# A change to a kernel

A Trainium2 kernel in Tile for eight cores. Each change is traced through the code before it is run; then its result is given, and at the end why.

## The inputs

From the reference program:

~~~python
kernel_name = 'mk_seq_preln_d1_jaxref_r8_76c04f'
_drawn_inputs = setup_float32
def setup_float32(seed: int=0):
    np.random.seed(seed)
    _w = jnp.asarray
    def _L0_attn_setup():
        import jax, jax.numpy as jnp
        import numpy as np
        D_MODEL = 128
        H = 16
        DH = D_MODEL // H
        WIN = 7
        PAD = WIN // 2
        B, L = (2, 512)
        key = jax.random.key(0)
        ks = jax.random.split(key, 12)
        s = lambda k, shape: jax.random.normal(k, shape, dtype=jnp.float32) * 0.02
        return {'x': jax.random.normal(ks[0], (B, L, D_MODEL), dtype=jnp.float32), 'wq': s(ks[1], (D_MODEL, D_MODEL)), 'wk': s(ks[2], (D_MODEL, D_MODEL)), 'wv': s(ks[3], (D_MODEL, D_MODEL)), 'wo': s(ks[4], (D_MODEL, D_MODEL)), 'bo': s(ks[5], (D_MODEL,)), 'cw1': s(ks[6], (H, 32, 1)), 'cb1': s(ks[7], (H, 32)), 'cw2': s(ks[8], (H, 32, 32)), 'cb2': s(ks[9], (H, 32)), 'cw3': s(ks[10], (H, 1, 32)), 'cb3': s(ks[11], (H, 1))}
    _L0_attn_in = _L0_attn_setup()
    def _L0_ffn_setup():
        import jax, jax.numpy as jnp
        import numpy as np
        HIDDEN = 128
        FFN = 512
        NUM_EXPERTS = 8
        TOP_K = 2
        BATCH, SEQ = (2, 256)
        key = jax.random.key(0)
        ks = jax.random.split(key, 6)
        s_h = 1.0 / np.sqrt(HIDDEN)
        s_f = 1.0 / np.sqrt(FFN)
        return {'hidden_states': jax.random.normal(ks[0], (BATCH, SEQ, HIDDEN), jnp.float32), 'gate_w': jax.random.uniform(ks[1], (HIDDEN, NUM_EXPERTS), jnp.float32, -s_h, s_h), 'gate_b': jax.random.uniform(ks[2], (NUM_EXPERTS,), jnp.float32, -s_h, s_h), 'w1': jax.random.uniform(ks[3], (NUM_EXPERTS, HIDDEN, FFN), jnp.float32, -s_h, s_h), 'w3': jax.random.uniform(ks[4], (NUM_EXPERTS, HIDDEN, FFN), jnp.float32, -s_h, s_h), 'w2': jax.random.uniform(ks[5], (NUM_EXPERTS, FFN, HIDDEN), jnp.float32, -s_f, s_f)}
    _L0_ffn_in = _L0_ffn_setup()
    _d = {'L0_attn_x': _L0_attn_in['x'], 'L0_attn_wq': _L0_attn_in['wq'], 'L0_attn_wk': _L0_attn_in['wk'], 'L0_attn_wv': _L0_attn_in['wv'], 'L0_attn_wo': _L0_attn_in['wo'], 'L0_attn_bo': _L0_attn_in['bo'], 'L0_attn_cw1': _L0_attn_in['cw1'], 'L0_attn_cb1': _L0_attn_in['cb1'], 'L0_attn_cw2': _L0_attn_in['cw2'], 'L0_attn_cb2': _L0_attn_in['cb2'], 'L0_attn_cw3': _L0_attn_in['cw3'], 'L0_attn_cb3': _L0_attn_in['cb3'], 'L0_ffn_gate_w': _L0_ffn_in['gate_w'], 'L0_ffn_gate_b': _L0_ffn_in['gate_b'], 'L0_ffn_w1': _L0_ffn_in['w1'], 'L0_ffn_w3': _L0_ffn_in['w3'], 'L0_ffn_w2': _L0_ffn_in['w2']}
    _x0 = _d['L0_attn_x']
    _d['L0_attn_x'] = jax.random.normal(jax.random.fold_in(jax.random.key(0), 1), (4, 1024, 128), dtype=_x0.dtype)
    del _x0
    return _d
def setup_float32(seed=0):
    import zlib
    import numpy as np
    out = dict(_drawn_inputs(seed))
    spreads = {}
    factors = {'L0_attn_wq': 8.0,
     'L0_attn_wk': 8.0,
     'L0_attn_wv': 2.694,
     'L0_attn_cw1': 64.0,
     'L0_attn_cb1': 64.0,
     'L0_attn_cw2': 64.0,
     'L0_attn_cb2': 64.0,
     'L0_attn_cw3': 64.0,
     'L0_ffn_gate_b': 3.245,
     'L0_attn_cb3': 8.0}
    for name, (base, spread) in spreads.items():
        noise = np.random.default_rng([zlib.crc32(name.encode()), seed]).standard_normal(out[name].shape)
        drawn = base * np.exp(spread * noise) if base else spread * noise
        out[name] = jnp.asarray(drawn.astype(out[name].dtype))
    for name, factor in factors.items():
        out[name] = (out[name] * factor).astype(out[name].dtype)
    return out
def setup_inputs():
    return {k: jnp.asarray(v).astype(jnp.bfloat16) for k, v in setup_float32(0).items()}
~~~

## The kernel

This version passes the check below.

~~~python
from concourse import mybir
import concourse.bass as bass
from concourse.ap import AP
from concourse.libnrt import CoreAddress, get_dma_mask_from_physical, logical_to_physical_core_id
F32 = mybir.dt.float32
BF = mybir.dt.bfloat16
U32 = mybir.dt.uint32
ALU = mybir.AluOpType
ACTF = mybir.ActivationFunctionType
AX = mybir.AxisListType
ET = mybir.EngineType
P = 128
D = 128
H = 16
W = 7
T = 512
NE = 8
FF = 512
EPS = 1e-5
def input_shard_spec():
    return {"L0_attn_x": (("core_a", "core_b"), None, None)}
def win(tile_ap, start, n):
    base = tile_ap[:, start:start + n]
    return AP(base.tensor, base.offset, [list(base.ap[0]), [1, W], [1, n]])
def bc(ap, axis, n):
    a = ap.unsqueeze(axis)
    s = list(a.shape)
    s[axis] = n
    return a.to_broadcast(s)
def kernel(tc, ins, outs):
    nc = tc.nc
    out = outs[0]
    I = {k.replace("L0_attn_", "").replace("L0_ffn_", "f_"): v[(slice(None),) * len(v.shape)] for k, v in ins.items()}
    x = I["x"]
    V, S, G, PE, SP = nc.vector, nc.scalar, nc.gpsimd, nc.tensor, nc.sync
    from contextlib import ExitStack
    with ExitStack() as es:
        cst = es.enter_context(tc.sbuf_pool(name="cst", bufs=1))
        wk = es.enter_context(tc.sbuf_pool(name="wk", bufs=2))
        hp = es.enter_context(tc.sbuf_pool(name="hp", bufs=4))
        ps = es.enter_context(tc.tile_pool(name="ps", bufs=1, space=bass.MemoryType.PSUM))
        def sb(shape, dt, name):
            return cst.tile(shape, dt, name=name)
        def bank(b, shape, dt=F32):
            return ps.tile(shape, dt, name="bank%d" % b, tag="bank%d" % b)
        half = SP.partition_id() % 2
        halfv = V.partition_id() % 2
        hmask = sb([6, 2], F32, "hmask")
        V.memset(hmask[:], 1.0)
        G.affine_select(out=hmask[:, 0:1], in_=hmask[:, 0:1], pattern=[[0, 1]], compare_op=ALU.is_ge, fill=0.0, base=-3, channel_multiplier=1)
        G.affine_select(out=hmask[:, 1:2], in_=hmask[:, 1:2], pattern=[[0, 1]], compare_op=ALU.is_ge, fill=0.0, base=2, channel_multiplier=-1)
        xs = sb([P, 2, 2, D], BF, "xs")
        xr = x[0, bass.ds(half * T, T), :].rearrange("(c p j) d -> c p (j d)", p=P, c=2)
        xh = sb([6, D], BF, "xh")
        wn = sb([P, 4, D], BF, "wn")
        cw2s = sb([P, 4, 32], BF, "cw2s")
        cw1s = sb([P, 4], BF, "cw1s")
        cb1s = sb([P, 4], BF, "cb1s")
        cb2s = sb([P, 4], BF, "cb2s")
        cw3s = sb([P, 4], BF, "cw3s")
        cb3s = sb([1, H], BF, "cb3s")
        bob = sb([1, D], BF, "bob")
        gws = sb([P, NE], BF, "gws")
        gbs = sb([1, NE], BF, "gbs")
        w1s = sb([P, NE, FF], BF, "w1s")
        w3s = sb([P, NE, FF], BF, "w3s")
        w2s = sb([P, NE, 4, D], BF, "w2s")
        with nc.allow_non_contiguous_dma(reason="tiny"):
            S.dma_start(out=cw1s[:], in_=I["cw1"].rearrange("(t h) j o -> (h j) (t o)", h=4))
            S.dma_start(out=cb1s[:], in_=I["cb1"].rearrange("(t h) j -> (h j) t", h=4))
            S.dma_start(out=cw2s[:], in_=I["cw2"].rearrange("(t h) j i -> (h j) t i", h=4))
        for i, k in enumerate(("wq", "wk", "wv")):
            S.dma_start(out=wn[:, i], in_=I[k][:, :])
        for c in range(2):
            SP.dma_start(out=xs[:, c].rearrange("p j d -> p (j d)"), in_=xr[c])
        SP.dma_start(out=xh[:], in_=x[0, 509:515, :])
        with nc.allow_non_contiguous_dma(reason="tiny"):
            SP.dma_start(out=cb2s[:], in_=I["cb2"].rearrange("(t h) j -> (h j) t", h=4))
            SP.dma_start(out=cw3s[:], in_=I["cw3"].rearrange("(t h) o i -> (h i) (t o)", h=4))
        SP.dma_start(out=cb3s[:], in_=I["cb3"].rearrange("h o -> o h"))
        SP.dma_start(out=wn[:, 3], in_=I["wo"][:, :])
        for e0, e1 in ((0, 2), (2, 4), (4, 6), (6, 8)):
            SP.dma_start(out=w1s[:, e0:e1], in_=I["f_w1"][e0:e1].rearrange("e d f -> d e f"))
            SP.dma_start(out=w3s[:, e0:e1], in_=I["f_w3"][e0:e1].rearrange("e d f -> d e f"))
            SP.dma_start(out=w2s[:, e0:e1].rearrange("p e c d -> p e (c d)"),
                         in_=I["f_w2"][e0:e1].rearrange("e (p c) d -> p e (c d)", c=4))
        def stats(dst, src, rows=P):
            st = wk.tile([P, 6], F32, name="lnst", bufs=4)
            V.bn_stats(st[:rows], src)
            V.bn_aggr(dst, st[:rows])
        def rstd(mv, n):
            rs = wk.tile([P, n], F32, name="lnrs%d" % n)
            G.tensor_scalar(rs[:], mv[:, :, 1], EPS, 1.0, ALU.add, ALU.mult)
            G.tensor_tensor(rs[:], rs[:], mhalf[:, 0:n], ALU.pow)
            return rs
        B = {}
        def lnapply(dst, src, mv, rs):
            return V.tensor_scalar(dst, src, mv, rs, ALU.subtract, ALU.mult)
        g1 = sb([P, 4, W], F32, "g1")
        h1c = sb([P, 4, W], BF, "h1c")
        g2 = sb([P, 4, W], F32, "g2")
        h2c = sb([P, 4, W], F32, "h2c")
        warm = sb([P, 1], F32, "warm")
        cw3m = sb([P, 4, 4], BF, "cw3m")
        gm = sb([P, W, 4, 4], BF, "gm")
        cmx = sb([P, H], F32, "cmx")
        cz = sb([P, W, H], F32, "cz")
        csum = sb([P, H], F32, "csum")
        conn2 = sb([P, 2, W, H], BF, "conn2")
        wT = sb([P, 4, D], BF, "wT")
        xnT = sb([P, T + 6], BF, "xnT")
        qT = sb([P, T], BF, "qT")
        kT = sb([P, T + 6], BF, "kT")
        vT = sb([P, T + 6], BF, "vT")
        xnh = sb([6, D], BF, "xnh")
        xn1 = [sb([P, 2, D], BF, "xn1%d" % c) for c in range(2)]
        utri = sb([P, P], BF, "utri")
        io8 = sb([P, NE], F32, "io8")
        io1 = sb([P, P, 4], BF, "io1")
        every = sb([P, 8, 2, 2, D], BF, "every")
        cc = es.enter_context(tc.collective(replica_groups=[list(range(8))], shared_outs=[every[:]], sems=2))
        of = out.rearrange("b s d -> (b s) d").rearrange("(r c p j) d -> c p r (j d)", p=P, r=8, c=2)
        def p_xn1(c):
            for j in range(2):
                lnapply(xn1[c][:, j], xs[:, c, j], mv1[:, 2 * c + j, 0:1], B["rs1", c][:, j:j + 1])
        def p_pt(c, b):
            B["p", c] = bank(b, [P, 2, P], BF)
            for j in range(2):
                PE.transpose(B["p", c][:, j], xn1[c][:, j], idb[:])
        def p_xnT(c, eng):
            eng(xnT[:, 3 + c * 256:3 + (c + 1) * 256].rearrange("d (p j) -> d j p", j=2), B["p", c][:])
        def p_mm(i, c, b):
            o, n = (3 + c * 256, 256) if i == 0 else (c * 262, 262 - c * 6)
            B["m", i, c] = bank(b, [P, n])
            PE.matmul(B["m", i, c][:], lhsT=wT[:, i], rhs=xnT[:, o:o + n], start=True, stop=True)
        def p_ev(i, c, eng):
            o, n = (c * 256, 256) if i == 0 else (c * 262, 262 - c * 6)
            eng((qT, kT, vT)[i][:, o:o + n], B["m", i, c][:])
        def pair(shape, dt, name):
            return [sb(shape, dt, "%s%d" % (name, c)) for c in range(2)]
        prod, ee, u2, fw = pair([P, W, 256], BF, "prod"), pair([P, 2, W, H], BF, "ee"), pair([P, 2, 2, W * H], BF, "u2"), pair([P, 2, W, H], BF, "fw")
        mx, z, den = pair([P, 2, H], F32, "mx"), pair([P, 2, W, H], F32, "z"), pair([P, 2, H], F32, "den")
        fwT, prod2 = pair([W * H, 256], BF, "fwT"), pair([P, W, 256], BF, "prod2")
        x2, xn2, xn2T, mv2 = pair([P, 2, D], F32, "x2"), pair([P, 2, D], BF, "xn2"), pair([P, 256], BF, "xn2T"), pair([P, 2, 2], F32, "mv2")
        m8, i8, oh, sel = pair([P, 2, 8], F32, "m8"), pair([P, 2, 8], U32, "i8"), pair([P, 2, 2, NE], BF, "oh"), pair([P, 2, NE], BF, "sel")
        posm, Gt, Ct = pair([P, 2, NE], BF, "posm"), pair([P, 2, 2, P, 4], BF, "Gt"), pair([P, 2, 2, P, 4], BF, "Ct")
        owt = pair([P, 2, 2, NE], F32, "owt")
        dl, th, ww, cw = pair([P, 2], F32, "dl"), pair([P, 2], F32, "th"), pair([P, 2, 2], F32, "ww"), pair([P, 2, NE], BF, "cw")
        xg, ysb, CT, mines = pair([P, NE, P], BF, "xg"), pair([P, NE, P], BF, "ysb"), pair([P, 2, NE, P], BF, "CT"), pair([P, 2, D], BF, "mine")
        def warm_pe(n, b, N=4):
            w_ = bank(b, [P, 4, P])
            for _ in range(n):
                PE.matmul(w_[:, 0:N], lhsT=ones[:], rhs=bc(ones[:], 1, N), start=True, stop=True)
        def s_prod(c, h, eng=V):
            t = c * 256 + h[0]
            n = h[1] - h[0]
            eng.tensor_tensor(prod[c][:, :, h[0]:h[1]], bc(qT[:, t:t + n], 1, W), win(kT, t, n), ALU.mult)
        def s_sc(c, j, b):
            if j == 0:
                B["sc", c] = bank(b, [P, 2, W, H])
            for w in range(W):
                PE.matmul(B["sc", c][:, j, w], lhsT=prod[c][:, w, j * P:(j + 1) * P], rhs=hB[:], start=True, stop=True)
        def s_mx(c):
            V.tensor_reduce(mx[c][:], B["sc", c][:].rearrange("p j w h -> p j h w"), AX.X, ALU.max)
        def s_z(c):
            V.tensor_tensor(z[c][:], B["sc", c][:], bc(mx[c][:], 2, W), ALU.subtract)
        def s_ee(c):
            S.activation(ee[c][:], z[c][:], ACTF.Exp, scale=float(8.0 ** -0.5))
        def s_u2(c):
            V.tensor_tensor(u2[c][:], bc(ee[c][:].rearrange("p j w h -> p j (w h)"), 1, 2), bc(conn2[:].rearrange("p k w h -> p k (w h)"), 2, 2), ALU.mult)
        def s_den(c):
            V.tensor_reduce(den[c][:], u2[c][:, 1].rearrange("p j (w h) -> p j h w", w=W), AX.X, ALU.add)
        def s_rec(c):
            V.reciprocal(den[c][:], den[c][:])
        def s_fw(c):
            V.tensor_tensor(fw[c][:], u2[c][:, 0].rearrange("p j (w h) -> p j w h", w=W), bc(den[c][:], 2, W), ALU.mult)
        def s_pft(c, b):
            B["pft", c] = bank(b, [W * H, 2, P], BF)
            for j in range(2):
                PE.transpose(B["pft", c][:, j], fw[c][:, j].rearrange("p w h -> p (w h)"), idb[:])
        def s_fwT(c):
            S.copy(fwT[c][:], B["pft", c][:].rearrange("q j p -> q (j p)"))
        def s_pa(c, b):
            B["pa", c] = bank(b, [P, 2, D])
            for j in range(2):
                PE.matmul(B["pa", c][:, j], lhsT=idb[:], rhs=xs[:, c, j], start=(j == 0), stop=False, skip_group_check=True)
                PE.matmul(B["pa", c][:, j], lhsT=ones[0:1, :], rhs=bob[:], start=False, stop=False, skip_group_check=True)
        def s_pf(c, g, b):
            B["pf", c, g] = bank(b, [P, 2, 256])
            for w in range(2 * g, min(2 * g + 2, W)):
                PE.matmul(B["pf", c, g][:, w - 2 * g], lhsT=esel[:, w], rhs=fwT[c][:], start=True, stop=True)
        def s_fx(c, g):
            n = min(2, W - 2 * g)
            fx = hp.tile([P, 2, 256], BF, name="fx")
            S.copy(fx[:, 0:n], B["pf", c, g][:, 0:n])
            B["pf", c, g] = fx
        def s_p2(c, g):
            n = min(2, W - 2 * g)
            V.tensor_tensor(prod2[c][:, 2 * g:2 * g + n], B["pf", c, g][:, 0:n], win(vT, c * 256, 256)[:, 2 * g:2 * g + n], ALU.mult)
        def s_proj(c, g, last=False):
            ws = range(2 * g, min(2 * g + 2, W))
            for w in ws:
                for j in range(2):
                    PE.matmul(B["pa", c][:, j], lhsT=prod2[c][:, w].rearrange("d (p j) -> d j p", j=2)[:, j], rhs=wT[:, 3], start=False, stop=(last and w == ws[-1]), skip_group_check=True)
        def s_stats(c):
            sts = [wk.tile([P, 6], F32, name="lnst", bufs=4) for _ in range(2)]
            for j in range(2):
                V.bn_stats(sts[j][:], B["pa", c][:, j])
            for j in range(2):
                V.bn_aggr(mv2[c][:, j], sts[j][:])
        def s_rstd(c):
            B["rs", c] = rstd(mv2[c], 2)
        def s_apply(c):
            for j in range(2):
                lnapply(xn2[c][:, j], B["pa", c][:, j], mv2[c][:, j, 0:1], B["rs", c][:, j:j + 1])
        def s_x2(c):
            S.copy(x2[c][:], B["pa", c][:])
        def s_pt(c, b):
            B["pt", c] = bank(b, [P, 2, P], BF)
            for j in range(2):
                PE.transpose(B["pt", c][:, j], xn2[c][:, j], idb[:])
        def s_xn2T(c):
            S.copy(xn2T[c][:], B["pt", c][:].rearrange("d j p -> d (j p)"))
        def s_pgb(c, b):
            B["pg", c] = bank(b, [P, 2, NE])
            PE.matmul(B["pg", c][:], lhsT=ones[0:1, :], rhs=bc(gbs[:], 1, 2), start=True, stop=False, skip_group_check=True)
        def s_pg(c):
            for j in range(2):
                PE.matmul(B["pg", c][:, j], lhsT=xn2T[c][:, j * P:(j + 1) * P], rhs=gws[:], start=False, stop=True, skip_group_check=True)
        def s_top(c):
            for j in range(2):
                V.max(m8[c][:, j], B["pg", c][:, j])
            for j in range(2):
                V.max_index(i8[c][:, j], m8[c][:, j], B["pg", c][:, j])
        def s_oh(c):
            V.tensor_tensor(oh[c][:], bc(bc(io8[:], 1, 2), 1, 2), bc(i8[c][:, :, 0:2].rearrange("p j k -> p k j"), 3, NE), ALU.is_equal)
        def s_sel(c):
            V.tensor_tensor(sel[c][:], oh[c][:, 0], oh[c][:, 1], ALU.add)
        def s_pp(c, b):
            pp = B["pp", c] = bank(b, [P, 2, NE])
            for l, j, i in ((utri, 0, 0), (ones, 1, 0), (utri, 1, 1)):
                for k in range(2):
                    PE.matmul(pp[:, j], lhsT=l[:], rhs=oh[c][:, k, i], start=(i == 0 and k == 0), stop=(i == j and k == 1))
        def s_posm(c):
            V.tensor_tensor(posm[c][:], B["pp", c][:], sel[c][:], ALU.mult)
        def s_G(c, q):
            V.tensor_tensor(Gt[c][:, q], bc(io1[:], 1, 2), bc(posm[c][:, :, 4 * q:4 * q + 4], 2, P), ALU.is_equal)
        def s_gw(c):
            G.tensor_tensor(dl[c][:], m8[c][:, :, 0], m8[c][:, :, 1], ALU.subtract)
            S.activation(th[c][:], dl[c][:], ACTF.Tanh, scale=0.5)
            G.tensor_scalar(ww[c][:, 0], th[c][:], 0.5, 0.5, ALU.mult, ALU.add)
            G.tensor_scalar(ww[c][:, 1], th[c][:], -0.5, 0.5, ALU.mult, ALU.add)
            G.tensor_tensor(owt[c][:], oh[c][:], bc(ww[c][:], 3, NE), ALU.mult)
            G.tensor_tensor(cw[c][:], owt[c][:, 0], owt[c][:, 1], ALU.add)
        def s_C(c, q):
            for j in range(2):
                G.tensor_tensor(Ct[c][:, q, j], Gt[c][:, q, j], bc(cw[c][:, j, 4 * q:4 * q + 4], 1, P), ALU.mult)
        def s_px(c, q, b):
            B["px", c, q] = bank(b, [P, P, 4])
            for j in range(2):
                PE.matmul(B["px", c, q][:], lhsT=xn2[c][:, j], rhs=Gt[c][:, q, j], start=(j == 0), stop=(j == 1))
        def s_xg(c, q):
            S.copy(xg[c][:, 4 * q:4 * q + 4], B["px", c, q][:].rearrange("d s e -> d e s"))
        def s_pct(c, q, b):
            B["pct", c, q] = bank(b, [P, 2, 4, P], BF)
            for e in range(4):
                for j in range(2):
                    PE.transpose(B["pct", c, q][:, j, e], Ct[c][:, q, j, :, e], idb[:])
        def s_CT(c, q, j, eng=None):
            (eng or S.copy)(CT[c][:, j, 4 * q:4 * q + 4], B["pct", c, q][:, j])
        def m_up(k):
            c, e = k // NE, k % NE
            p1 = B["p1", k] = bank(k % 2, [P, 4, P])
            p3 = B["p3", k] = bank(2 + k % 2, [P, 4, P])
            for f in range(4):
                PE.matmul(p1[:, f], lhsT=w1s[:, e].rearrange("d (p c) -> d c p", c=4)[:, f], rhs=xg[c][:, e], start=True, stop=True)
            for f in range(4):
                PE.matmul(p3[:, f], lhsT=w3s[:, e].rearrange("d (p c) -> d c p", c=4)[:, f], rhs=xg[c][:, e], start=True, stop=True)
        def m_s1(k):
            B["s1", k] = hp.tile([P, 4, P], BF, name="s1")
            S.activation(B["s1", k][:], B["p1", k][:], ACTF.Silu)
        def m_hh(k):
            B["hh", k] = hp.tile([P, 4, P], BF, name="hh")
            V.tensor_tensor(B["hh", k][:], B["s1", k][:], B["p3", k][:], ALU.mult)
        def m_down(k, b):
            c, e = k // NE, k % NE
            if e % 4 == 0:
                B["ys", k // 4] = bank(b, [P, 4, P])
            for f in range(4):
                PE.matmul(B["ys", k // 4][:, e % 4], lhsT=B["hh", k][:, f], rhs=w2s[:, e, f], start=(f == 0), stop=(f == 3))
        def s_ysb(c, e0, e1):
            S.copy(ysb[c][:, e0:e1], B["ys", 2 * c + e0 // 4][:, e0 % 4:(e1 - 1) % 4 + 1])
        def s_yp(c, b):
            B["yp", c] = bank(b, [P, 2, D])
        def s_scat(c, e0, e1):
            for e in range(e0, e1):
                for j in range(2):
                    PE.matmul(B["yp", c][:, j], lhsT=CT[c][:, j, e], rhs=ysb[c][:, e], start=(e == 0 and j == 0), stop=(e == NE - 1), skip_group_check=True)
        def s_mine(c):
            V.tensor_tensor(mines[c][:], B["yp", c][:], x2[c][:], ALU.add)
        ordered = dict(engines={ET.PE, ET.Activation, ET.DVE, ET.Pool})
        def send(c):
            mine = mines[c]
            for arm in tc.SwitchCoreId([ET.Pool, ET.SP], n=128):
                r = arm.logical % 8
                base = arm.logical - r
                dst = logical_to_physical_core_id(base, 0)
                if r == 0:
                    if c == 0:
                        cc.wait_entry_barrier(synchronizes=[every[:]])
                    G.tensor_copy(every[:, 0, c], mine[:])
                    tot = sum(bin(get_dma_mask_from_physical(logical_to_physical_core_id(base + q, 0), dst)).count("1") for q in range(1, 8))
                    cc.wait_inc(cc.sems[c], tot, acquire=[every[:, :, c]])
                    SP.dma_start(out=of[c], in_=every[:, :, c].rearrange("p r j d -> p r (j d)"))
                else:
                    me = logical_to_physical_core_id(arm.logical, 0)
                    pa_ = CoreAddress.from_physical(dst)
                    cc.remote_dma(every[:, r, c], mine[:], remote_sem=cc.sems[c], pid=pa_.pnc, routing_id=pa_.rid,
                                  dma_engine_mask=get_dma_mask_from_physical(me, dst))
        A_, V_ = S.copy, V.tensor_copy
        with tc.manual_schedule(**ordered):
            ones = sb([P, P], BF, "ones")
            V.memset(ones[:], 1.0)
            esel = sb([W * H, W, P], BF, "esel")
            V.memset(esel[:].rearrange("q w d -> q (w d)"), 1.0)
            idb = sb([P, P], BF, "idb")
            G.affine_select(out=idb[:], in_=ones[:], pattern=[[-1, P]], compare_op=ALU.is_equal, fill=0.0, base=0, channel_multiplier=1)
            posi = sb([P, P], mybir.dt.int32, "posi")
            G.iota(posi[:], pattern=[[1, P]], base=0, channel_multiplier=0)
            tl = sb([P, 1], F32, "tl")
            S.activation(tl[:], ones[:, 0:1], ACTF.Gelu)
            mhalf = sb([P, 5], F32, "mhalf")
            V.memset(mhalf[:], -0.5)
            G.affine_select(out=esel[:].rearrange("q w (h d) -> q w h d", d=8), in_=esel[:].rearrange("q w (h d) -> q w h d", d=8),
                            pattern=[[-16, W], [-1, H], [0, 8]], compare_op=ALU.is_equal, fill=0.0, base=0, channel_multiplier=1)
            hB = sb([P, H], BF, "hB")
            G.affine_select(out=hB[:], in_=ones[:, 0:H], pattern=[[-8, H]], compare_op=ALU.is_ge, fill=0.0, base=0, channel_multiplier=1)
            G.affine_select(out=hB[:], in_=hB[:], pattern=[[8, H]], compare_op=ALU.is_ge, fill=0.0, base=7, channel_multiplier=-1)
            m4 = sb([P, 4], BF, "m4")
            pos = sb([P, W], F32, "pos")
            hI = sb([6, 6], BF, "hI")
            bd = sb([P, 4, P], BF, "bd")
            V.memset(bd[:].rearrange("p a b -> p (a b)"), 0.0)
            mv1 = sb([P, 5, 2], F32, "mv1")
            V.memset(mv1[:], 1.0)
            V.tensor_scalar(pos[:], posi[:, 0:W], 1.0 / 6.0, None, ALU.mult)
            V.tensor_scalar(hI[:], idb[0:6, 0:6], hmask[:, bass.ds(halfv, 1)], None, ALU.mult)
            warm_pe(7, 4)
            st1 = [wk.tile([P, 6], F32, name="st1", bufs=5) for _ in range(5)]
            for j in range(2):
                V.bn_stats(st1[j][:], xs[:, 0, j])
            for j in range(2):
                V.bn_aggr(mv1[:, j], st1[j][:])
            B["rs1", 0] = rstd(mv1[:, 0:2], 2)
            for j in range(2):
                V.bn_stats(st1[2 + j][:], xs[:, 1, j])
            V.bn_stats(st1[4][0:6], xh[:])
            for j in range(2):
                V.bn_aggr(mv1[:, 2 + j], st1[2 + j][:])
            V.bn_aggr(mv1[0:6, 4], st1[4][0:6])
            B["rs1", 1] = rstd(mv1[:, 2:5], 3)
            pw = bank(5, [P, 3, D], BF)
            for i in range(3):
                PE.transpose(pw[:, i], wn[:, i], idb[:])
            V.tensor_tensor(g1[:], bc(cw1s[:], 2, W), bc(pos[:], 1, 4), ALU.mult)
            V.tensor_tensor(g1[:], g1[:], bc(cb1s[:], 2, W), ALU.add)
            S.activation(h1c[:], g1[:], ACTF.Gelu)
            p_xn1(0)
            for h in range(4):
                r = slice(32 * h, 32 * h + 32)
                V.transpose(out=bd[r, :, r], in_=cw2s[r, :, :])
            p_pt(0, 2)
            p_xnT(0, A_)
            A_(wT[:, 0:3], pw[:, 0:3])
            pc2 = bank(0, [P, 4, W])
            for t in range(4):
                PE.matmul(pc2[:, t], lhsT=bd[:, t], rhs=h1c[:, t], start=True, stop=True)
            p_xn1(1)
            lnapply(xnh[:], xh[:], mv1[0:6, 4, 0:1], B["rs1", 1][0:6, 2:3])
            V.tensor_tensor(g2[:], pc2[:], bc(cb2s[:], 2, W), ALU.add)
            S.activation(h2c[:], g2[:], ACTF.Gelu)
            G.affine_select(out=m4[:], in_=ones[:, 0:4], pattern=[[-32, 4]], compare_op=ALU.is_ge, fill=0.0, base=0, channel_multiplier=1)
            G.affine_select(out=m4[:], in_=m4[:], pattern=[[32, 4]], compare_op=ALU.is_ge, fill=0.0, base=31, channel_multiplier=-1)
            G.dma_start(out=bob[:], in_=I["bo"].unsqueeze(0))
            G.dma_start(out=gws[:], in_=I["f_gate_w"][:, :])
            G.dma_start(out=gbs[:], in_=I["f_gate_b"].unsqueeze(0))
            p_mm(0, 0, 6)
            p_pt(1, 3)
            pth = bank(0, [P, 6])
            PE.matmul(pth[:], lhsT=xnh[:], rhs=hI[:], start=True, stop=True)
            p_ev(0, 0, A_)
            p_xnT(1, V_)
            V_(xnT[:, 0:3], pth[:, 0:3])
            V_(xnT[:, T + 3:T + 6], pth[:, 3:6])
            S.activation(warm[:], h2c[:, 0, 0:1], ACTF.Exp)
            p_mm(1, 0, 7)
            p_mm(0, 1, 1)
            p_mm(1, 1, 2)
            V.tensor_tensor(cw3m[:], bc(cw3s[:], 2, 4), bc(m4[:], 1, 4), ALU.mult)
            V.tensor_tensor(gm[:], bc(h2c[:].rearrange("p t w -> p w t"), 3, 4), bc(cw3m[:], 1, W), ALU.mult)
            p_ev(1, 0, V_)
            pc3 = bank(5, [P, W, H])
            PE.matmul(pc3[:], lhsT=ones[:], rhs=gm[:].rearrange("p w t h -> p (w t h)"), start=True, stop=False)
            PE.matmul(pc3[:], lhsT=ones[0:1, :], rhs=bc(cb3s[:], 1, W), start=False, stop=True)
            s_prod(0, (0, 128))
            s_sc(0, 0, 4)
            s_prod(0, (128, 256))
            s_sc(0, 1, 4)
            V.tensor_reduce(cmx[:], pc3[:].rearrange("p w h -> p h w"), AX.X, ALU.max)
            V.tensor_tensor(cz[:], pc3[:], bc(cmx[:], 1, W), ALU.subtract)
            S.activation(cz[:], cz[:], ACTF.Exp)
            p_ev(0, 1, A_)
            p_ev(1, 1, A_)
            s_prod(1, (0, 128), G)
            s_prod(1, (128, 256), G)
            p_mm(2, 0, 3)
            p_mm(2, 1, 6)
            pwo = bank(0, [P, D], BF)
            PE.transpose(pwo[:], wn[:, 3], idb[:])
            s_pa(0, 7)
            warm_pe(4, 5)
            s_mx(0)
            s_z(0)
            s_ee(0)
            p_ev(2, 0, A_)
            p_ev(2, 1, A_)
            A_(wT[:, 3], pwo[:])
            V.tensor_reduce(csum[:], cz[:].rearrange("p w h -> p h w"), AX.X, ALU.add)
            V.reciprocal(csum[:], csum[:])
            V.tensor_tensor(cz[:], cz[:], bc(csum[:], 1, W), ALU.mult)
            V_(conn2[:, 0], cz[:])
            V.tensor_scalar(conn2[:, 1], cz[:], 1e-9, None, ALU.add)
            G.affine_select(out=utri[:], in_=ones[:], pattern=[[1, P]], compare_op=ALU.is_ge, fill=0.0, base=0, channel_multiplier=-1)
            G.tensor_copy(io8[:], posi[:, 0:NE])
            G.iota(io1[:], pattern=[[1, P], [0, 4]], base=1, channel_multiplier=0, allow_small_or_imprecise_dtypes=True)
            s_u2(0)
            s_den(0)
            s_rec(0)
            s_fw(0)
            s_pft(0, 5)
            s_fwT(0)
            s_sc(1, 0, 6)
            s_sc(1, 1, 6)
            s_mx(1)
            s_z(1)
            s_ee(1)
            for g, b in enumerate((0, 2, 1, 3)):
                s_pf(0, g, b)
            s_fx(0, 1)
            s_p2(0, 0)
            s_u2(1)
            s_fx(0, 2)
            s_p2(0, 1)
            s_proj(0, 0)
            s_p2(0, 3)
            s_proj(0, 1)
            s_p2(0, 2)
            s_proj(0, 3, False)
            s_proj(0, 2, True)
            S.activation(warm[:], ee[1][:, 0, 0, 0:1], ACTF.Silu)
            s_den(1)
            s_rec(1)
            warm_pe(2, 3)
            s_stats(0)
            s_rstd(0)
            s_fw(1)
            s_pft(1, 4)
            s_fwT(1)
            s_pgb(0, 0)
            s_pa(1, 6)
            s_apply(0)
            s_pt(0, 5)
            s_xn2T(0)
            s_pf(1, 0, 2)
            s_pf(1, 1, 3)
            s_pg(0)
            s_x2(0)
            s_fx(1, 0)
            s_fx(1, 1)
            s_p2(1, 0)
            s_top(0)
            s_pf(1, 2, 2)
            s_pf(1, 3, 3)
            s_oh(0)
            s_pp(0, 1)
            s_fx(1, 2)
            s_fx(1, 3)
            s_sel(0)
            s_proj(1, 0)
            s_p2(1, 1)
            s_posm(0)
            s_G(0, 0)
            s_px(0, 0, 4)
            s_xg(0, 0)
            s_gw(0)
            s_G(0, 1)
            s_p2(1, 2)
            s_p2(1, 3)
            m_up(0)
            s_px(0, 1, 5)
            s_proj(1, 1)
            s_proj(1, 2, False)
            s_proj(1, 3, True)
            m_s1(0)
            s_xg(0, 1)
            m_hh(0)
            for k in range(1, 13):
                m_up(k)
                if k >= 2:
                    m_down(k - 2, (4, 5, 4, 5)[(k - 2) // 4])
                if k == 1:
                    s_stats(1)
                    s_rstd(1)
                    s_C(0, 0)
                    s_C(0, 1)
                if k == 2:
                    s_x2(1)
                    s_apply(1)
                    s_pgb(1, 5)
                    s_pt(1, 7)
                if k == 3:
                    s_xn2T(1)
                    s_pg(1)
                if k == 4:
                    s_top(1)
                    s_oh(1)
                    s_pp(1, 7)
                if k == 5:
                    s_sel(1)
                    s_posm(1)
                    s_gw(1)
                    s_G(1, 0)
                    s_pct(0, 0, 6)
                if k == 6:
                    s_ysb(0, 0, 4)
                    s_CT(0, 0, 0)
                    s_px(1, 0, 7)
                if k == 7:
                    s_CT(0, 0, 1)
                    s_pct(0, 1, 4)
                    s_xg(1, 0)
                    s_G(1, 1)
                    s_C(1, 0)
                    s_C(1, 1)
                if k == 8:
                    s_CT(0, 1, 0)
                    s_px(1, 1, 6)
                if k == 9:
                    s_CT(0, 1, 1)
                    s_xg(1, 1)
                    s_yp(0, 7)
                    s_scat(0, 0, 4)
                if k == 10:
                    s_ysb(0, 4, 8)
                if k == 11:
                    s_scat(0, 4, 8)
                    s_pct(1, 0, 6)
                if k == 12:
                    s_CT(1, 0, 0)
                m_s1(k)
                m_hh(k)
                if k == 12:
                    s_mine(0)
        send(0)
        with tc.manual_schedule(**ordered):
            for k in range(13, 18):
                if k < 16:
                    m_up(k)
                m_down(k - 2, (4, 5, 4, 5)[(k - 2) // 4])
                if k == 13:
                    s_CT(1, 0, 1)
                    s_pct(1, 1, 7)
                if k == 14:
                    s_CT(1, 1, 0)
                if k == 15:
                    s_ysb(1, 0, 4)
                    s_yp(1, 6)
                if k < 16:
                    m_s1(k)
                    m_hh(k)
                if k == 15:
                    s_CT(1, 1, 1)
                if k == 16:
                    s_scat(1, 0, 4)
                    s_ysb(1, 4, 6)
            s_scat(1, 4, 6)
            s_ysb(1, 6, 8)
            s_scat(1, 6, 8)
            s_mine(1)
        send(1)
~~~

## The check

Each version is built for the chip and then run in the instruction-level simulator with its race detector on. The run must end, and the outputs must be finite and agree with the reference within bounds. A version can fail by a data race, a semaphore race, a deadlock, NaN or inf, wrong values, a read of memory that it has not written, or a refusal by the build. The simulator fills memory that was never written with NaN and refuses most reads of bytes that still belong to an earlier tile. Tile gives a tile its slot at its first write; tiles of one tag take their slots in the order in which the code first writes them, while other ready work may be reordered; a deadlock over slots is found when the kernel is built.

## Change 1, to the kernel above

~~~diff
--- before.py
+++ after.py
@@ -245,9 +245,11 @@
             V.tensor_tensor(posm[c][:], B["pp", c][:], sel[c][:], ALU.mult)
         def s_G(c, q):
             V.tensor_tensor(Gt[c][:, q], bc(io1[:], 1, 2), bc(posm[c][:, :, 4 * q:4 * q + 4], 2, P), ALU.is_equal)
-        def s_gw(c):
+        def s_dl(c):
             G.tensor_tensor(dl[c][:], m8[c][:, :, 0], m8[c][:, :, 1], ALU.subtract)
+        def s_th(c):
             S.activation(th[c][:], dl[c][:], ACTF.Tanh, scale=0.5)
+        def s_cw(c):
             G.tensor_scalar(ww[c][:, 0], th[c][:], 0.5, 0.5, ALU.mult, ALU.add)
             G.tensor_scalar(ww[c][:, 1], th[c][:], -0.5, 0.5, ALU.mult, ALU.add)
             G.tensor_tensor(owt[c][:], oh[c][:], bc(ww[c][:], 3, NE), ALU.mult)
@@ -345,7 +347,7 @@
             V.memset(mv1[:], 1.0)
             V.tensor_scalar(pos[:], posi[:, 0:W], 1.0 / 6.0, None, ALU.mult)
             V.tensor_scalar(hI[:], idb[0:6, 0:6], hmask[:, bass.ds(halfv, 1)], None, ALU.mult)
-            warm_pe(7, 4)
+            warm_pe(9, 4)
             st1 = [wk.tile([P, 6], F32, name="st1", bufs=5) for _ in range(5)]
             for j in range(2):
                 V.bn_stats(st1[j][:], xs[:, 0, j])
@@ -358,20 +360,21 @@
             for j in range(2):
                 V.bn_aggr(mv1[:, 2 + j], st1[2 + j][:])
             V.bn_aggr(mv1[0:6, 4], st1[4][0:6])
-            B["rs1", 1] = rstd(mv1[:, 2:5], 3)
-            pw = bank(5, [P, 3, D], BF)
-            for i in range(3):
-                PE.transpose(pw[:, i], wn[:, i], idb[:])
             V.tensor_tensor(g1[:], bc(cw1s[:], 2, W), bc(pos[:], 1, 4), ALU.mult)
             V.tensor_tensor(g1[:], g1[:], bc(cb1s[:], 2, W), ALU.add)
             S.activation(h1c[:], g1[:], ACTF.Gelu)
+            B["rs1", 1] = rstd(mv1[:, 2:5], 3)
+            pw = bank(5, [P, 3, D], BF)
+            for i in range(2):
+                PE.transpose(pw[:, i], wn[:, i], idb[:])
+            A_(wT[:, 0:2], pw[:, 0:2])
+            warm_pe(2, 4)
             p_xn1(0)
             for h in range(4):
                 r = slice(32 * h, 32 * h + 32)
                 V.transpose(out=bd[r, :, r], in_=cw2s[r, :, :])
             p_pt(0, 2)
             p_xnT(0, A_)
-            A_(wT[:, 0:3], pw[:, 0:3])
             pc2 = bank(0, [P, 4, W])
             for t in range(4):
                 PE.matmul(pc2[:, t], lhsT=bd[:, t], rhs=h1c[:, t], start=True, stop=True)
@@ -384,10 +387,11 @@
             G.dma_start(out=bob[:], in_=I["bo"].unsqueeze(0))
             G.dma_start(out=gws[:], in_=I["f_gate_w"][:, :])
             G.dma_start(out=gbs[:], in_=I["f_gate_b"].unsqueeze(0))
-            p_mm(0, 0, 6)
             p_pt(1, 3)
             pth = bank(0, [P, 6])
             PE.matmul(pth[:], lhsT=xnh[:], rhs=hI[:], start=True, stop=True)
+            p_mm(0, 0, 6)
+            warm_pe(1, 4)
             p_ev(0, 0, A_)
             p_xnT(1, V_)
             V_(xnT[:, 0:3], pth[:, 0:3])
@@ -399,37 +403,36 @@
             V.tensor_tensor(cw3m[:], bc(cw3s[:], 2, 4), bc(m4[:], 1, 4), ALU.mult)
             V.tensor_tensor(gm[:], bc(h2c[:].rearrange("p t w -> p w t"), 3, 4), bc(cw3m[:], 1, W), ALU.mult)
             p_ev(1, 0, V_)
+            pwo = bank(0, [P, 2, D], BF)
+            for i in range(2):
+                PE.transpose(pwo[:, i], wn[:, 2 + i], idb[:])
+            p_ev(0, 1, A_)
+            p_ev(1, 1, A_)
+            A_(wT[:, 2:4], pwo[:])
             pc3 = bank(5, [P, W, H])
             PE.matmul(pc3[:], lhsT=ones[:], rhs=gm[:].rearrange("p w t h -> p (w t h)"), start=True, stop=False)
             PE.matmul(pc3[:], lhsT=ones[0:1, :], rhs=bc(cb3s[:], 1, W), start=False, stop=True)
+            warm_pe(2, 3)
             s_prod(0, (0, 128))
             s_sc(0, 0, 4)
             s_prod(0, (128, 256))
             s_sc(0, 1, 4)
             V.tensor_reduce(cmx[:], pc3[:].rearrange("p w h -> p h w"), AX.X, ALU.max)
             V.tensor_tensor(cz[:], pc3[:], bc(cmx[:], 1, W), ALU.subtract)
-            S.activation(cz[:], cz[:], ACTF.Exp)
-            p_ev(0, 1, A_)
-            p_ev(1, 1, A_)
+            S.activation(conn2[:, 0], cz[:], ACTF.Exp)
             s_prod(1, (0, 128), G)
             s_prod(1, (128, 256), G)
             p_mm(2, 0, 3)
             p_mm(2, 1, 6)
-            pwo = bank(0, [P, D], BF)
-            PE.transpose(pwo[:], wn[:, 3], idb[:])
             s_pa(0, 7)
-            warm_pe(4, 5)
+            warm_pe(7, 5)
             s_mx(0)
             s_z(0)
             s_ee(0)
             p_ev(2, 0, A_)
             p_ev(2, 1, A_)
-            A_(wT[:, 3], pwo[:])
-            V.tensor_reduce(csum[:], cz[:].rearrange("p w h -> p h w"), AX.X, ALU.add)
-            V.reciprocal(csum[:], csum[:])
-            V.tensor_tensor(cz[:], cz[:], bc(csum[:], 1, W), ALU.mult)
-            V_(conn2[:, 0], cz[:])
-            V.tensor_scalar(conn2[:, 1], cz[:], 1e-9, None, ALU.add)
+            V.tensor_reduce(csum[:], conn2[:, 0].rearrange("p w h -> p h w"), AX.X, ALU.add)
+            V.scalar_tensor_tensor(conn2[:, 1], bc(csum[:], 1, W), 1e-9, conn2[:, 0], ALU.mult, ALU.add)
             G.affine_select(out=utri[:], in_=ones[:], pattern=[[1, P]], compare_op=ALU.is_ge, fill=0.0, base=0, channel_multiplier=-1)
             G.tensor_copy(io8[:], posi[:, 0:NE])
             G.iota(io1[:], pattern=[[1, P], [0, 4]], base=1, channel_multiplier=0, allow_small_or_imprecise_dtypes=True)
@@ -437,10 +440,10 @@
             s_den(0)
             s_rec(0)
             s_fw(0)
+            s_sc(1, 0, 6)
+            s_sc(1, 1, 6)
             s_pft(0, 5)
             s_fwT(0)
-            s_sc(1, 0, 6)
-            s_sc(1, 1, 6)
             s_mx(1)
             s_z(1)
             s_ee(1)
@@ -460,7 +463,7 @@
             S.activation(warm[:], ee[1][:, 0, 0, 0:1], ACTF.Silu)
             s_den(1)
             s_rec(1)
-            warm_pe(2, 3)
+            warm_pe(3, 3)
             s_stats(0)
             s_rstd(0)
             s_fw(1)
@@ -468,44 +471,52 @@
             s_fwT(1)
             s_pgb(0, 0)
             s_pa(1, 6)
+            warm_pe(2, 3)
+            s_pf(1, 0, 2)
             s_apply(0)
             s_pt(0, 5)
+            s_fx(1, 0)
             s_xn2T(0)
-            s_pf(1, 0, 2)
             s_pf(1, 1, 3)
             s_pg(0)
+            s_p2(1, 0)
+            s_fx(1, 1)
             s_x2(0)
-            s_fx(1, 0)
-            s_fx(1, 1)
-            s_p2(1, 0)
             s_top(0)
+            s_oh(0)
             s_pf(1, 2, 2)
+            s_proj(1, 0)
+            s_pp(0, 1)
+            s_sel(0)
             s_pf(1, 3, 3)
-            s_oh(0)
-            s_pp(0, 1)
             s_fx(1, 2)
             s_fx(1, 3)
-            s_sel(0)
-            s_proj(1, 0)
-            s_p2(1, 1)
+            warm_pe(2, 4)
             s_posm(0)
             s_G(0, 0)
             s_px(0, 0, 4)
             s_xg(0, 0)
-            s_gw(0)
+            s_dl(0)
             s_G(0, 1)
+            s_px(0, 1, 5)
+            s_p2(1, 1)
             s_p2(1, 2)
             s_p2(1, 3)
+            s_proj(1, 1)
             m_up(0)
-            s_px(0, 1, 5)
-            s_proj(1, 1)
             s_proj(1, 2, False)
             s_proj(1, 3, True)
             m_s1(0)
             s_xg(0, 1)
+            s_th(0)
+            s_cw(0)
             m_hh(0)
             for k in range(1, 13):
                 m_up(k)
+                if k == 7:
+                    s_px(1, 0, 7)
+                if k == 8:
+                    s_pct(0, 1, 4)
                 if k >= 2:
                     m_down(k - 2, (4, 5, 4, 5)[(k - 2) // 4])
                 if k == 1:
@@ -513,78 +524,76 @@
                     s_rstd(1)
                     s_C(0, 0)
                     s_C(0, 1)
+                    s_pgb(1, 5)
                 if k == 2:
                     s_x2(1)
                     s_apply(1)
-                    s_pgb(1, 5)
+                if k == 3:
                     s_pt(1, 7)
-                if k == 3:
+                if k == 4:
                     s_xn2T(1)
                     s_pg(1)
-                if k == 4:
+                if k == 5:
                     s_top(1)
                     s_oh(1)
+                    s_dl(1)
+                    s_pct(0, 0, 6)
                     s_pp(1, 7)
-                if k == 5:
+                if k == 6:
+                    s_CT(0, 0, 0)
                     s_sel(1)
                     s_posm(1)
-                    s_gw(1)
                     s_G(1, 0)
-                    s_pct(0, 0, 6)
-                if k == 6:
-                    s_ysb(0, 0, 4)
-                    s_CT(0, 0, 0)
-                    s_px(1, 0, 7)
                 if k == 7:
                     s_CT(0, 0, 1)
-                    s_pct(0, 1, 4)
+                    s_ysb(0, 0, 4)
+                    s_G(1, 1)
+                if k == 8:
                     s_xg(1, 0)
-                    s_G(1, 1)
+                    s_px(1, 1, 6)
+                if k == 9:
+                    s_th(1)
+                    s_cw(1)
                     s_C(1, 0)
                     s_C(1, 1)
-                if k == 8:
                     s_CT(0, 1, 0)
-                    s_px(1, 1, 6)
-                if k == 9:
-                    s_CT(0, 1, 1)
-                    s_xg(1, 1)
                     s_yp(0, 7)
                     s_scat(0, 0, 4)
                 if k == 10:
+                    s_CT(0, 1, 1)
+                if k == 11:
+                    s_xg(1, 1)
                     s_ysb(0, 4, 8)
-                if k == 11:
                     s_scat(0, 4, 8)
+                if k == 12:
+                    s_mine(0)
                     s_pct(1, 0, 6)
-                if k == 12:
-                    s_CT(1, 0, 0)
                 m_s1(k)
                 m_hh(k)
-                if k == 12:
-                    s_mine(0)
         send(0)
         with tc.manual_schedule(**ordered):
-            for k in range(13, 18):
-                if k < 16:
-                    m_up(k)
+            for k in range(13, 16):
+                m_up(k)
                 m_down(k - 2, (4, 5, 4, 5)[(k - 2) // 4])
                 if k == 13:
-                    s_CT(1, 0, 1)
+                    s_CT(1, 0, 0)
                     s_pct(1, 1, 7)
                 if k == 14:
+                    s_CT(1, 0, 1)
+                if k == 15:
                     s_CT(1, 1, 0)
-                if k == 15:
+                m_s1(k)
+                m_hh(k)
+                if k == 13:
                     s_ysb(1, 0, 4)
-                    s_yp(1, 6)
-                if k < 16:
-                    m_s1(k)
-                    m_hh(k)
-                if k == 15:
-                    s_CT(1, 1, 1)
-                if k == 16:
-                    s_scat(1, 0, 4)
-                    s_ysb(1, 4, 6)
-            s_scat(1, 4, 6)
-            s_ysb(1, 6, 8)
-            s_scat(1, 6, 8)
+            s_yp(1, 6)
+            s_scat(1, 0, 4)
+            m_down(14, 5)
+            s_CT(1, 1, 1)
+            s_ysb(1, 4, 7)
+            m_down(15, 5)
+            s_scat(1, 4, 7)
+            s_ysb(1, 7, 8)
+            s_scat(1, 7, 8)
             s_mine(1)
         send(1)
~~~

### Trace

1. The diff, hunk by hunk.
 - `s_gw` splits into `s_dl` (Pool), `s_th` (ScalarE) and `s_cw` (Pool), over `dl`, `th`, `ww`, `owt`, `cw`.
 - The bank 4 warm-up grows to 9. `pw` (bank 5) now carries two transposes, copied earlier into `wT[:, 0:2]`. The Gelu prelude moves up, and `warm_pe(2, 4)` is added.
 - `p_mm(0, 0, 6)` moves behind `pth`; `warm_pe(1, 4)` is added.
 - `pwo` (bank 0) now carries wv and wo and is copied to `wT[:, 2:4]`. `p_ev(0, 1)` and `p_ev(1, 1)` move up, and `warm_pe(2, 3)` is added.
 - The convolution softmax is left unnormalised: Exp writes `conn2[:, 0]`, and a `scalar_tensor_tensor` writes `conn2[:, 1]`.
 - `s_sc(1, *)` moves ahead of `s_pft(0, 5)`. More warm-ups go on banks 3, 4 and 5. The `s_pf(1, *)`, `s_proj` and `s_px(0, 1, 5)` calls are reordered.
 - In the expert loop, `s_px(1, 0, 7)` and `s_pct(0, 1, 4)` sit before `m_down`. The steps `s_pt(1)`, `s_xn2T(1)`, `s_top(1)`, `s_xg(1, *)`, `s_CT` and `s_mine(0)` move to later trips.
 - The tail loop runs 13 to 15 and then a straight sequence; `ysb` is copied as 4, 3 and 1 experts.

2. The `wT` split. Are all four slices written before use? `A_(wT[:, 0:2], pw[:, 0:2])` precedes `p_mm(0, 0, 6)` and the `p_mm(1, ...)` calls. `A_(wT[:, 2:4], pwo[:])` precedes `p_mm(2, 0, 3)` and `s_proj`. The `pwo` transposes read `wn[:, 2]` and `wn[:, 3]`, both loaded by DMA at the top. Bank 0 goes pc2, pth, pwo: pc2 is read by the `g2` add and pth by the two `V_(xnT...)` copies, all earlier on VectorE.

3. The new `conn2`. Is the arithmetic the same? With e = exp(cz) and s = sum of e, the old numerator was e/s and the denominator term e/s + 1e-9. The new ones are e and s·1e-9 + e, so both scale by s, and `s_fw` divides the scale out. The subtraction of `cmx` keeps e at or below 1 and the largest term at 1, so s is at least about 1. The sum goes to fp32 `csum`. Operands: `bc(csum[:], 1, W)` and `conn2[:, 0]` are both [P, 7, 16] in SBUF from partition 0, so the two-quadrant warning does not apply. Extra rounding of e to bf16 is of the order of the old rounding of `conn2`.

4. Banks before the loop.
 - `warm_pe(7, 5)` follows pc3, whose readers are the `cmx` and `cz` instructions on VectorE, listed earlier.
 - `s_sc(1, 0, 6)` follows `p_mm(2, 1, 6)`, read by `p_ev(2, 1, A_)`.
 - `s_pf(1, 3, 3)` needs `s_fx(1, 1)`. ScalarE runs fx(1,0), xn2T(0), fx(1,1) in that order, and each of them needs only PE work placed ahead of `s_pf(1, 3, 3)`, so no cycle forms.
 - `warm_pe(2, 4)` waits for `s_fwT(1)`; `s_px(0, 1, 5)` waits for `s_xn2T(0)`.
 - Tag `fx` has four slots. The fifth tile, `fx(1,2)`, takes the slot read by `s_p2(0, 1)`, and the sixth the slot read by `s_p2(0, 2)`, both earlier on VectorE.

5. Loop, first trips.
 - k=1: `m_up(1)` writes banks 1 and 3, freed by `s_posm(0)` and `s_fx(1, 3)`. `s_pgb(1, 5)` waits for `s_xg(0, 1)`, which ScalarE has queued after s1(0).
 - k=2: `m_down(0)` opens bank 4, freed by `s_xg(0, 0)`.
 - k=3: `s_pt(1, 7)` follows the stats, apply and x2 reads of `pa` 0.
 - k=4: `s_xn2T(1)`, then `s_pg(1)`.
 - k=5: `s_top(1)` reads bank 5; `s_pp(1, 7)` waits for xn2T(1).
 - k=6: `m_down(4)` opens bank 5 after `s_top(1)`; `s_G(1, 0)` writes `Gt`.

6. Trips 7 and 8, where chunk 1 starts. Which expert input does each `m_up` read? `c, e = k // NE, k % NE`, so m_up(7) has c=0, e=7 and m_up(8) has c=1, e=0. Its moving operand is `rhs=xg[c][:, e]`, which is `xg[1][:, 0]`.
 The only writer of `xg[1]` is `s_xg`. Before the change `s_xg(1, 0)` stood under `if k == 7`. Now `if k == 7` holds `s_CT(0, 0, 1)`, `s_ysb(0, 0, 4)` and `s_G(1, 1)`, while `if k == 8` holds `s_xg(1, 0)` and `s_px(1, 1, 6)`. The loop body begins with `m_up(k)`, so in trip 8 the eight matmuls of m_up(8) are issued first and the copy into `xg[1][:, 0:4]` comes after them.

7. Could anything order the copy first? Dependencies are tracked from accesses in program order. At m_up(8) no write of `xg[1]` exists, so there is no read-after-write edge. The later copy instead gets a write-after-read edge on those matmuls. By that edge, m_up(8) cannot slide behind it either.
 Could another writer cover those bytes? `pair([P, NE, P], BF, "xg")` makes `xg0` and `xg1` as separate tiles in a one-buffer pool, with no memset. `s_xg(0, *)` writes `xg[0]` only. Nothing closes this: expert 0 of chunk 1 multiplies bytes never written.
 m_up(9) to m_up(11) come after the copy. m_up(12) reads `xg[1][:, 4]`, written by `s_xg(1, 1)` at k=11, so only m_up(8) is affected.

8. Remaining places.
 - Bank 4 at k=10: `m_down(8)` opens `ys` 2, though `s_CT(0, 1, 1)`, the last reader of `pct(0, 1)`, is written after it in that trip. ScalarE reaches that copy after s1(9), which needs no TensorE work queued behind m_up(9), so TensorE waits and goes on. No cycle follows.
 - k=12: `s_pct(1, 0, 6)` follows `s_xg(1, 1)`.
 - Tail: `s_pct(1, 1, 7)` follows `s_mine(0)`, and `s_yp(1, 6)` follows `s_CT(1, 0, 1)`. `s_ysb(1, 4, 7)` reads downs 12 to 14, all issued, and `s_ysb(1, 7, 8)` follows m_down(15). `s_scat(1, 4, 7)` comes after `s_CT(1, 1, 1)`.
 - `send` is untouched.

9. Weighing. One fault is found and it holds on every schedule: the read of `xg[1][:, 0]` by m_up(8) before any write. It is met at that matmul, before NaN could reach an output. A build that objects to a tile with no slot at its first read, or a NaN noticed downstream, would be other faces of the same fault, less likely to be the label. The forecast is a read of never-written memory.

Verdict before the run: it reads memory that it has not written, or goes out of bounds (chance of passing: 3 in 100).

### Result

The version read memory that it had not written, or went out of bounds.

~~~text
concourse.bass_interp.WorkerFailure: Worker process crashed during simulation: 1 (exit code 1), 2 (exit code 1), 3 (exit code 1), 4 (exit code 1), 5 (exit code 1), 6 (exit code 1), 7 (exit code 1), 8 (exit code 1)
Worker 1 raised RuntimeError: Attempt to read data for sbuf tensor xg1_231 (id: 96) accessed memory that's uninitialized
(The other workers' errors are in this exception's `raised`, and on stderr.)
~~~

## Trying a fix

Step 7 of the trace found this fault. The `xg1` named in the message is `xg[1]` from `pair`: `m_up(8)` reads `xg[1][:, 0]` before `s_xg(1, 0)`, moved under `if k == 8`, writes it. The repair must put that copy between `s_px(1, 0, 7)` and `m_up(8)`, so it returns to trip 7.

~~~diff
--- before.py
+++ after.py
@@ -548,7 +548,7 @@
                     s_CT(0, 0, 1)
                     s_ysb(0, 0, 4)
+                    s_xg(1, 0)
                     s_G(1, 1)
                 if k == 8:
-                    s_xg(1, 0)
                     s_px(1, 1, 6)
                 if k == 9:
~~~

The copy now fills experts 0 to 3 of `xg[1]` before `m_up(8)`, and `s_xg(1, 1)` at k=11 still precedes `m_up(12)`. TensorE now waits for ScalarE there, but the copy needs only `s_px(1, 0, 7)`, queued earlier, so no cycle forms. Bank 7 is freed sooner for `s_yp(0, 7)`. What remains is a fault that the first one hid, in the later bank order, or a value outside the bounds through the unnormalised `conn2`; both look unlikely. Chance of passing: 90 in 100.

The patched version passed the check.

The run confirms that filling `xg[1][:, 0:4]` in trip 7 removes the refused read; the patched version was not run on a chip. It cures the fault and gives up the copy's later trip: ScalarE now takes it before `m_s1(7)`. The forecast's "the copy needs only `s_px(1, 0, 7)`" is too narrow: `s_CT(0, 0, 1)` and `s_ysb(0, 0, 4)` precede it on ScalarE, though TensorE queues their inputs earlier too.

## Why change 1 failed

The deciding rule is Tile's: dependencies follow the order of accesses in the code. A read traced before any write has nothing to wait for, and the later write is only ordered after that read.

Before the change the copy stood in the trip before `m_up(8)`, so Tile made the matmuls wait for it. A chip would be harmed too (not run): the code lets expert 0 of the second chunk multiply whatever bytes lie there.

The trace in hindsight. Steps 6 and 7 decided it, and they hold.

Step 1 has one false statement: it lists `s_CT` and `s_mine(0)` among the steps that move to later trips. `s_mine(0)` stays under `if k == 12` and only moves ahead of `m_s1(k)`, and `s_CT(0, 0, 0)` and `s_CT(0, 0, 1)` stay in trips 6 and 7; only the other `s_CT` calls move to later trips or to the tail.

The result settles the doubt in step 9, whether a build objection or a downstream NaN would come first: the simulator refused the read. The bank and slot orders that steps 4, 5 and 8 found free of cycles stay in the patched version, apart from the earlier copy out of bank 7, and that version passed the check.

To carry over. When a software-pipelined loop's producer moves to a later trip, take the consumer's index arithmetic at the chunk boundary (here k=8) and check that the producer's call comes before the consumer's in the order of the code: in an earlier trip, or ahead of it within the same trip.
